# A change to a kernel

A Trainium2 kernel in Tile. Each change is traced through the code before it is run; then its result is given, and at the end why.

## The inputs

The reference program's inputs, by name, type and shape:

~~~text
L0_attn_x: float32 [1, 4096, 256]
L0_attn_Wq: float32 [256, 256]
L0_attn_bq: float32 [256]
L0_attn_Wk: float32 [256, 256]
L0_attn_bk: float32 [256]
L0_attn_Wv: float32 [256, 256]
L0_attn_bv: float32 [256]
L0_attn_Wo: float32 [256, 256]
L0_attn_bo: float32 [256]
L0_attn_dp_w1: float32 [256, 128]
L0_attn_dp_b1: float32 [128]
L0_attn_ln_g: float32 [128]
L0_attn_ln_b: float32 [128]
L0_attn_dp_w2: float32 [128, 1]
L0_attn_dp_b2: float32 [1]
L0_attn_g_w1: float32 [1, 16]
L0_attn_g_b1: float32 [16]
L0_attn_g_w2: float32 [16, 1]
L0_attn_g_b2: float32 [1]
L0_ffn_w_shared_in: float32 [256, 512]
L0_ffn_w_shared_out: float32 [256, 256]
L0_ffn_w1_shared: float32 [256, 512]
L0_ffn_w2: float32 [8, 256, 256]
L0_ffn_w_gate: float32 [256, 8]
L0_ffn_gate_bias: float32 [8]
L0_c: float32 [1, 256]
L0_wmod: float32 [256, 1536]
L1_attn_Wq: float32 [256, 256]
L1_attn_Wk: float32 [256, 256]
L1_attn_Wv: float32 [256, 256]
L1_attn_Wb: float32 [256, 4]
L1_attn_Wgamma: float32 [256, 4]
L1_attn_rot_logit: float32 [4]
L1_attn_conv_q: float32 [256, 4]
L1_attn_conv_k: float32 [256, 4]
L1_attn_conv_v: float32 [256, 4]
L1_attn_o_norm_w: float32 [64]
L1_attn_Wo: float32 [256, 256]
L1_attn_frac_conv_w: float32 [4, 256, 2]
L1_attn_frac_gate_w: float32 [256, 1]
L1_attn_frac_gate_b: float32 [1]
L1_attn_mixer_norm_w: float32 [256]
L1_ffn_weight_q: int8 [256, 256]
L1_ffn_weight_scale: float32 [256]
L1_ffn_bias: float32 [256]
L1_c: float32 [1, 256]
L1_wmod: float32 [256, 1536]
~~~

## The kernel

This version passes the check below. Parts that the changes do not touch are left out, as marked.

~~~python
from contextlib import ExitStack
import concourse.bass as bass
import concourse.tile as tile
from concourse import mybir
from concourse._compat import with_exitstack
F32 = mybir.dt.float32
F32R = mybir.dt.float32r
BF16 = mybir.dt.bfloat16
I8 = mybir.dt.int8
I32 = mybir.dt.int32
AF = mybir.ActivationFunctionType
ALU = mybir.AluOpType
AX = mybir.AxisListType
PSUM = bass.MemoryType.PSUM
P = 128
S = 4096
C = 256
NT = S // P
NB = S // 512
MASKED = -1e30
LN_EPS = 1e-5
V_N = 16 * 17 + 15
AHEAD = 4
HIGH = -4096
ROUND = 12582912.0
K_ID = 0
K_ONE = K_ID + P
K_RANK = K_ONE + 1
K_N = K_RANK + 8
C_QK = 0
C_KQ = C_QK + P
C_N = C_KQ + P
D_INC = 0
D_CH = D_INC + P
D_EYE = D_CH + 4
D_N = D_EYE + 16 * 32
LEAD = 26
RATE = 14 / 15
KEPT = 9
# ... lines 40 to 62 left out
class _Net:
    def __init__(self, ctx, tc, a, out):
        self.ctx, self.tc, self.nc, self.a, self.out = ctx, tc, tc.nc, a, out
        self.n = 0
    def t(self, pool, shape, tag, dt=F32, bufs=None):
        self.n += 1
        more = {} if bufs is None else {"bufs": bufs}
        return pool.tile(shape, dt, tag=tag, name=f"{tag}_{self.n}", **more)
    def rows(self, pool, vec, n, tag):
        t = self.t(pool, [P, n], tag)
        self.nc.sync.dma_start(out=t, in_=vec.partition_broadcast(P))
        return t
    def cols(self, pool, vec, n, tag):
        t = self.t(pool, [P, n], tag)
        self.nc.sync.dma_start(out=t, in_=vec.rearrange("(k p) -> p k", p=P))
        return t
    def weight(self, pool, w, n, tag):
        t = self.t(pool, [P, 2, n], tag)
        self.nc.sync.dma_start(out=t, in_=w.rearrange("(k p) n -> p k n", p=P))
        return t
    def power(self, pool, src, n, tag):
        r = self.t(pool, [P, n], tag)
        self.nc.gpsimd.tensor_tensor(r, src, self.mhalf[:, 0:n], ALU.pow)
        return r
    def normed(self, pool, srcs, width, tag):
        nc = self.nc
        st = self.t(pool, [P, 4, 6], tag + "st")
# ... lines 90 to 102 left out
    def transposed(self, psum, tag, src, outs, scale, bias):
        nc = self.nc
        for k in range(2):
            ps = self.t(psum, [P, 512], tag)
            for s in range(4):
                nc.tensor.transpose(
                    ps[:, s * P : (s + 1) * P], src[:, s, k * P : (k + 1) * P], self.ident
                )
            nc.scalar.activation(
                outs[k], ps, AF.Identity, bias=bias[:, k : k + 1], scale=scale[:, k : k + 1]
            )
    def mm(self, out, lhsT, rhs, start=True, skip=False):
        self.tc.keep_in_program_order(
            self.nc.tensor.matmul(out, lhsT, rhs, start=start, stop=True, skip_group_check=skip)
        )
    def setup(self):
        nc, a = self.nc, self.a
        self.const = cp = self.ctx.enter_context(self.tc.tile_pool(name="const", bufs=1))
        self.k = self.t(cp, [P, K_N], "k")
        nc.sync.dma_start(out=self.k, in_=a["const_k"])
        self.ident = self.k[:, K_ID : K_ID + P]
        self.identb = self.t(cp, [P, P], "identb", BF16)
# ... lines 125 to 127 left out
        with self.tc.tile_pool(name="modw", bufs=2) as wp, self.tc.tile_pool(
# ... lines 129 to 131 left out
    def modulation(self, layer, wp, pp):
# ... lines 133 to 142 left out
        ps = self.t(pp, [P, 8], "pc")
        for n, part in enumerate((0, 1, 3, 4)):
            for ch in range(2):
                for k in range(2):
                    nc.tensor.matmul(
                        ps[:, 2 * n + ch : 2 * n + ch + 1],
                        wm[:, k, part * C + ch * P : part * C + (ch + 1) * P],
                        sc[:, k : k + 1],
                        start=(k == 0),
                        stop=(k == 1),
                    )
        col = self.t(cp, [P, 8], f"col{layer}")
        nc.vector.tensor_copy(col, ps)
        for n, name in ((2, "ca"), (6, "cb")):
            nc.vector.tensor_scalar(col[:, n : n + 2], col[:, n : n + 2], 1.0, None, ALU.add)
        m["sa"], m["ca"], m["sb"], m["cb"] = (col[:, 2 * n : 2 * n + 2] for n in range(4))
        for part, name in ((2, "ga"), (5, "gb"), (3, "sbr"), (4, "cbr")):
            if layer == 0 and part in (3, 4):
                continue
            pr = self.t(pp, [P, C], "pr")
# ... lines 163 to 169 left out
            elif name == "cbr":
                nc.vector.tensor_scalar(row, pr, 1.0, None, ALU.add)
            else:
                g = self.t(wp, [P, C], "g")
                nc.vector.tensor_copy(g, pr)
# ... lines 175 to 177 left out
                ng = self.t(wp, [P, C], "ng")
                nc.vector.tensor_scalar(ng, g, -1.0, 0.25, ALU.mult, ALU.max)
                nc.vector.tensor_tensor(ng, ng, g, ALU.max)
                nc.vector.tensor_tensor(row, sign, ng, ALU.mult)
            m[name] = row
        return m
    def attention(self):
        nc, tc, a = self.nc, self.tc, self.a
        ap_ = self.ctx_attn
        self.vall = self.t(ap_, [P, NT, V_N], "vall")
        self.kts = [[self.t(ap_, [P, S], f"kt{i}{p}", F32R) for p in range(2)] for i in range(2)]
        for pair in self.kts:
            for kt in pair:
                nc.gpsimd.memset(kt.bitcast(F32), 1.0)
        nc.gpsimd.memset(self.vall, 1.0)
        dp = self.ctx.enter_context(tc.tile_pool(name="halves", bufs=1, space=bass.MemoryType.DRAM))
# ... lines 194 to 198 left out
        nc.gpsimd.dma_start(out=causal, in_=a["const_causal"])
        self.masks = []
        for at in (C_QK, C_KQ):
            four = self.t(wp, [P, 4, P], f"mask{at}", BF16)
            nc.vector.tensor_copy(four, causal[:, at : at + P].unsqueeze(1).to_broadcast([P, 4, P]))
            self.masks.append(four)
        self.mxs = [self.t(wp, [P, 4, 4, 2 + NB], f"mx{i}") for i in range(2)]
        for m in self.mxs:
            nc.gpsimd.memset(m, MASKED)
        with ExitStack() as c:
            e = c.enter_context
            self.qp = e(tc.tile_pool(name="q", bufs=AHEAD))
            self.pexp = e(tc.tile_pool(name="pexp", bufs=10))
            self.small = e(tc.tile_pool(name="asmall", bufs=2))
            self.ps_e = e(tc.tile_pool(name="ps_e", bufs=3, space=PSUM))
            self.ps_m = e(tc.tile_pool(name="ps_m", bufs=2, space=PSUM))
            self.ps_o = e(tc.tile_pool(name="ps_o", bufs=1, space=PSUM))
            self.interleave([(g, T if g % 2 == 0 else NB - 1 - T) for g in range(4) for T in range(NB)])
    def interleave(self, steps):
        halves = [2 * (4 * T + 3) for _, T in steps]
        start = [sum(halves[:k]) for k in range(len(steps) + 1)]
        order = []
        for k in range(len(steps)):
            order += [(k, False)] * 3 + ([(k - 1, True)] if k else []) + [(k, False)] * (halves[k] - 3)
        order.append((len(steps) - 1, True))
        need = [order.index((k, True)) + 1 for k in range(len(steps))]
        first = [order.index((k, False)) for k in range(len(steps))] + [len(order)]
        streams = {}
        self.q, done, due = {}, 0, 0.0
        def ahead(upto):
            nonlocal done
            while done < upto:
                k, _ = order[done]
                if k not in streams:
                    streams[k] = self.maxima(*steps[k], k)
                next(streams[k], None)
                done += 1
        self.load_keys(1)
        for k in range(AHEAD):
            self.load_queries(*steps[k])
        ahead(need[0])
        due, values, tail = float(done), None, None
        for i, (g, T) in enumerate(steps):
            if i and i + AHEAD - 1 < len(steps):
                self.load_queries(*steps[i + AHEAD - 1])
            if i in (9, 17):
                self.load_keys(g + 1)
            ahead(need[i])
            due = max(due, done)
            limit = first[min(i + AHEAD, len(steps))]
            main = self.weighted(g, T)
            for n in range(halves[i] // 2):
                for half in range(2):
                    made = next(main)
                    at = start[i] + 2 * n + half + 1
                    rates = [
                        (need[k] - due) / max(start[k] - 4 - at, 1)
                        for k in range(i + 1, min(i + AHEAD, len(steps)))
                    ]
                    due = min(due + max([0.0, *rates]), limit)
                    ahead(round(due))
                if tail is not None:
                    tail()
                    tail = None
                if values is not None:
                    tail = values()
                values = made
        tail = values()
        tail()
    def load_keys(self, g, b=None):
        cols = slice(0, S) if b is None else slice(512 * b, 512 * (b + 1))
        for h in range(4):
            pair, par = divmod(h, 2)
            r = 48 * (4 * g + h)
            self.nc.sync.dma_start(
                out=self.kts[g % 2][pair][64 * par : 64 * par + 48, cols].bitcast(F32),
                in_=self.kd[r : r + 48, cols],
            )
    def load_queries(self, g, T):
        cols = slice(512 * T, 512 * (T + 1))
        qs = [self.t(self.qp, [P, 512], f"q{pair}", F32R) for pair in range(2)]
        for h in range(4):
            pair, par = divmod(h, 2)
            r = 48 * (4 * g + h)
            self.nc.sync.dma_start(
                out=qs[pair][64 * par : 64 * par + 48, :].bitcast(F32), in_=self.qd[r : r + 48, cols]
            )
        self.q[g, T] = qs
    def attn_inputs(self):
        nc, tc, a = self.nc, self.tc, self.a
        m = self.mods[0]
        gate = self.t(self.ctx_attn, [P, NT], "gate")
        with tc.tile_pool(name="aw", bufs=1) as wp, tc.tile_pool(name="ain", bufs=2) as ip, tc.tile_pool(
            name="aps", bufs=8, space=PSUM
        ) as pp:
# ... lines 294 to 318 left out
            xs = a["L0_attn_x"].rearrange("o (n p) c -> p (o n) c", p=P)
            for b in range(NB):
                x4 = self.t(ip, [P, 4, C], "x4")
                nc.sync.dma_start(out=x4, in_=xs[:, 4 * b : 4 * b + 4, :])
                xn = self.normed(ip, [x4[:, s, :] for s in range(4)], C, "a")
                cols = slice(512 * b, 512 * (b + 1))
                hT = self.t(ip, [P, 2, 512], "hT")
                self.transposed(pp, "ps", xn, [hT[:, k, :] for k in range(2)], m["ca"], m["sa"])
# ... lines 327 to 329 left out
                ):
                    for ch in range(2):
                        ps = self.t(pp, [P, 512], "ps")
                        for k in range(2):
                            nc.tensor.matmul(
                                ps, w[:, k, ch * P : (ch + 1) * P], hT[:, k, :], start=(k == 0), stop=(k == 1)
                            )
                        full = self.t(ip, [P, 512], "full")
                        nc.scalar.activation(full, ps, AF.Identity, bias=bias[:, ch : ch + 1], scale=scale)
                        half = self.t(ip, [P, 2, 512], "half")
                        nc.vector.tensor_scalar(
                            half[:, 0, :].bitcast(I32), full.bitcast(I32), HIGH, None, ALU.bitwise_and
                        )
                        nc.gpsimd.tensor_tensor(half[:, 1, :], full, half[:, 0, :], ALU.subtract)
                        rows = dst[3 * P * ch : 3 * P * (ch + 1), cols].rearrange("(c i) n -> c i n", i=3)
                        for i, of in kinds:
                            nc.sync.dma_start(out=rows[:, i, :], in_=half[:, of, :])
                self.load_keys(0, b)
                for s2 in range(2):
                    ps = self.t(pp, [P, 2, C], "ps")
# ... lines 350 to 355 left out
                    for s in range(2):
                        nc.vector.tensor_tensor(
                            self.values(4 * b + 2 * s2 + s),
                            ps[:, s, :].rearrange("p (h d) -> p h d", d=16),
                            bv.rearrange("p (h d) -> p h d", d=16),
# ... lines 361 to 372 left out
                for s in range(4):
                    nc.tensor.transpose(pt[:, s * P : (s + 1) * P], hn[:, s, :], self.ident)
                gel = self.t(ip, [P, 512], "gel")
                nc.scalar.activation(gel, pt, AF.Gelu, bias=lnb, scale=lng)
                pd = self.t(pp, [16, 512], "ps")
                nc.tensor.matmul(pd, w2b, gel, start=True, stop=True)
                g16 = self.t(ip, [16, 512], "g16")
                nc.scalar.activation(g16, pd, AF.Gelu, bias=gbias, scale=gw1)
                pg = self.t(pp, [P, 4], "ps")
                for s in range(4):
                    nc.tensor.matmul(
                        pg[:, s : s + 1], g16[:, s * P : (s + 1) * P], gw2, start=True, stop=True
                    )
                nc.vector.tensor_copy(glog[:, 4 * b : 4 * b + 4], pg)
            nc.scalar.activation(gate, glog, AF.Tanh, bias=gb2)
            for n in range(NT):
                v = self.values(n)
                nc.gpsimd.tensor_scalar(v, v, gate[:, n : n + 1], 1.0, ALU.mult, ALU.mult)
    def values(self, n):
        return self.vall[:, n, 0 : 16 * 17].rearrange("p (h d) -> p h d", d=17)[:, :, 0:16]
    def maxima(self, g, T, k):
        nc = self.nc
        kts, qs = self.kts[g % 2], self.q[g, T]
        mx = self.mxs[k % 2]
        def logits(ps, pair, s, at, lo, w, masked=False):
            for par in range(2):
                rows = slice(64 * par, 64 * par + 48)
                self.mm(
                    ps[:, par, at : at + w],
                    qs[pair][rows, s * P : (s + 1) * P],
                    kts[pair][rows, lo : lo + w],
                    start=not masked,
                    skip=masked,
                )
        def largest(ps, pair, s, at, w, col):
            nc.vector.tensor_reduce(mx[:, 2 * pair : 2 * pair + 2, s, col], ps[:, :, at : at + w], AX.X, ALU.max)
        for pair in range(2):
            ps = self.t(self.ps_m, [P, 2, 512], "m")
            for par in range(2):
                self.mm(ps[:, par, :], self.identb, self.masks[0].rearrange("p s k -> p (s k)"), skip=True)
            for s in range(4):
                logits(ps, pair, s, P * s, 512 * T + P * s, P, masked=True)
            nc.vector.tensor_reduce(
                mx[:, 2 * pair : 2 * pair + 2, :, 0],
                ps.rearrange("p h (s k) -> p h s k", k=P),
                AX.X,
                ALU.max,
            )
            yield
            for group in ((1, 3), (2,)):
                ps = self.t(self.ps_m, [P, 2, 512], "m")
                at = 0
                for s in group:
                    logits(ps, pair, s, at, 512 * T, P * s)
                    at += P * s
                at = 0
                for s in group:
                    largest(ps, pair, s, at, P * s, 1)
                    at += P * s
                if T or (pair, group) != (1, (2,)):
                    yield
            for s in range(4):
                for ch in range(T):
                    ps = self.t(self.ps_m, [P, 2, 512], "m")
                    logits(ps, pair, s, 0, 512 * ch, 512)
                    largest(ps, pair, s, 0, 512, 2 + ch)
                    if (pair, s, ch) != (1, 3, T - 1):
                        yield
        nm = self.t(self.small, [P, 4, 4], "nm")
        nc.vector.tensor_reduce(nm, mx[:, :, :, 0 : 2 + T], AX.X, ALU.max, negate=True)
        pad = self.t(self.small, [P, 4, 4, 2], "pad")
        hi = pad[:, :, :, 0].rearrange("p s h -> p h s")
        nc.vector.tensor_scalar(hi.bitcast(I32), nm.bitcast(I32), HIGH, None, ALU.bitwise_and)
        nc.vector.tensor_tensor(pad[:, :, :, 1].rearrange("p s h -> p h s"), nm, hi, ALU.subtract)
        yield
        ps = self.t(self.ps_m, [P, 2, 512], "m")
        for s in range(4):
            self.mm(ps[0:8, 0, s * P : (s + 1) * P], pad[:, s].rearrange("p h z -> p (h z)"), self.ident)
        rows = self.t(self.small, [8, 512], "mrow")
        nc.scalar.copy(rows, ps[0:8, 0, :])
        for h in range(4):
            pair, par = divmod(h, 2)
            nc.sync.dma_start(
                out=qs[pair][64 * par + 48 : 64 * par + 50, :].bitcast(F32), in_=rows[2 * h : 2 * h + 2, :]
            )
        yield
    def weighted(self, g, T):
        nc = self.nc
        kts, qs = self.kts[g % 2], self.q.pop((g, T))
        po = self.t(self.ps_o, [P, 512], "o")
        units = [((j, 0, 512),) for j in range(4 * T)]
        units.append(tuple((4 * T + r, P * r, P) for r in range(4)))
        units.append(((4 * T, P, 384), (4 * T + 2, 384, P)))
        units.append(((4 * T + 1, 256, 256),))
        def times_values(n, es):
            at = 0
            for i, (j, lo, w) in enumerate(units[n]):
                for h in range(4):
                    head = 17 * (4 * g + h)
                    self.mm(
                        po[32 * h : 32 * h + 32, lo : lo + w],
                        self.vall[:, j, head : head + 32],
                        es[h][:, at : at + w],
                        start=(n == 0 and i == 0),
                        skip=True,
                    )
                at += w
            if n + 1 < len(units):
                return None
            ot = self.t(self.small, [P, 512], "ot")
            nc.scalar.copy(ot, po)
            return lambda: self.divided(g, T, ot)
        for n, unit in enumerate(units):
            masked = n == 4 * T
            width = sum(w for _, _, w in unit)
            es = []
            for pair in range(2):
                pss = [self.t(self.ps_e, [P, 512], "e") for par in range(2)]
                if masked:
                    for ps in pss:
                        self.mm(ps, self.identb, self.masks[1].rearrange("p s k -> p (s k)"), skip=True)
                at = 0
                for j, lo, w in unit:
                    for par in range(2):
                        rows = slice(64 * par, 64 * par + 50)
                        self.mm(
                            pss[par][:, at : at + w],
                            kts[pair][rows, j * P : (j + 1) * P],
                            qs[pair][rows, lo : lo + w],
                            start=not masked,
                            skip=masked,
                        )
                    at += w
                for ps in pss:
                    e = self.t(self.pexp, [P, 512], "e")
                    nc.scalar.activation(e[:, 0:width], ps[:, 0:width], AF.Exp)
                    es.append(e)
                yield lambda n=n, es=es: times_values(n, es)
    def divided(self, g, T, ot):
        nc = self.nc
        ps = self.t(self.ps_m, [P, 2, 512], "m")
        pt = ps[:, 0, :].rearrange("p (s h d) -> p s h d", h=4, d=32)
        for s in range(4):
            self.tc.keep_in_program_order(
                nc.tensor.transpose(pt[:, s].rearrange("p h d -> p (h d)"), ot[:, s * P : (s + 1) * P], self.ident)
            )
        rec = self.t(self.small, [P, 4, 4], "rec")
        nc.vector.reciprocal(rec, pt[:, :, :, 16])
        nc.vector.tensor_tensor(
            self.o[:, 4 * T : 4 * T + 4, 64 * g : 64 * (g + 1)].rearrange("p s (h d) -> p s h d", d=16),
            pt[:, :, :, 0:16],
            rec.unsqueeze(3).to_broadcast([P, 4, 4, 16]),
            ALU.mult,
        )
    def mixture(self):
        nc, tc = self.nc, self.tc
        with ExitStack() as c:
            e = c.enter_context
            self.mw = e(tc.tile_pool(name="mw", bufs=1))
            self.ms = e(tc.tile_pool(name="ms", bufs=2))
            self.pa = e(tc.tile_pool(name="mpa", bufs=4, space=PSUM))
            self.pb = e(tc.tile_pool(name="mpb", bufs=4, space=PSUM))
            self.mixture_weights()
            for f in self.before_experts(0):
                f()
            for b in range(NB):
                ahead = self.before_experts(b + 1) if b + 1 < NB else []
                slots = [0, 0, 1, 2, 3, 5, 7, 7, 9, 10, 10, 11, 12, 13, 14, 15, 16, 17]
                for n, f in enumerate(self.experts(b)):
                    f()
                    while ahead and slots[-len(ahead)] <= n:
                        ahead.pop(0)()
    def halves(self, full, high, low, ordered=True):
        nc = self.nc
        cut = self.t(self.ms, [P, 512], "cut")
        ins = nc.vector.tensor_scalar(cut.bitcast(I32), full.bitcast(I32), HIGH, None, ALU.bitwise_and)
        if ordered:
            self.dv(ins)
        nc.scalar.copy(high, cut)
        nc.gpsimd.tensor_tensor(low, full, cut, ALU.subtract)
    def mixture_weights(self):
        nc, a, wp = self.nc, self.a, self.mw
# ... lines 555 to 557 left out
        def load(b):
            nc.sync.dma_start(out=self.x[:, 4 * b : 4 * b + 4, :], in_=xs[:, 4 * b : 4 * b + 4, :])
# ... lines 560 to 570 left out
        for name, tag in (("L0_ffn_w_shared_in", "wsi"), ("L0_ffn_w1_shared", "w1s")):
# ... lines 572 to 574 left out
            for k in range(2):
                self.halves(full[:, k], t[:, 0, k], t[:, 1, k], ordered=False)
            w["in"].append(t)
        w["so"] = self.weight(wp, a["L0_ffn_w_shared_out"], C, "wso")
        nc.gpsimd.tensor_tensor(
# ... lines 580 to 583 left out
        for k in range(2):
            for e in range(0, 8, 2):
                es = slice(e, e + 2)
                full = self.t(self.ms, [P, 2, C], "w2f")
                nc.sync.dma_start(
                    out=full,
                    in_=a["L0_ffn_w2"][es, k * P : (k + 1) * P, :].rearrange("e p c -> p e c"),
                )
                nc.vector.tensor_tensor(full, full, gb2, ALU.mult)
# ... lines 593 to 596 left out
    def before_experts(self, b):
# ... lines 598 to 610 left out
        nm = self.t(sp, [P, 4], "nm")
        xn = self.t(sp, [P, 4, C], "xn", bufs=1)
        def biased(b):
            if b < NB:
                x4 = self.x[:, 4 * b : 4 * b + 4, :]
                nc.gpsimd.tensor_tensor(x4, x4, w["bo"].unsqueeze(1).to_broadcast([P, 4, C]), ALU.add)
        def attended(k):
            ps = self.t(self.pa, [P, 512], "a")
            for s in range(4):
                self.tp(ps[:, s * P : (s + 1) * P], self.o[:, 4 * b + s, k * P : (k + 1) * P], self.ident)
            nc.scalar.copy(oT[:, k, :], ps)
            if k == 0 and b == 0:
                biased(0)
        def projected(half):
            ps = self.t(self.pa, [P, 2, C], "a")
            for s2 in range(2):
                s = 2 * half + s2
                for k in range(2):
                    self.mma(ps[:, s2, :], oT[:, k, s * P : (s + 1) * P], w["o"][:, k, :], k, 2)
            xh = x4[:, 2 * half : 2 * half + 2, :]
            self.dv(nc.vector.tensor_tensor(xh, ps, xh, ALU.add))
            for s in (2 * half, 2 * half + 1):
                self.dv(nc.vector.bn_stats(st[:, s, :], x4[:, s, :]))
        def statistics():
            for s in range(4):
                self.dv(nc.vector.bn_aggr(mv[:, s, :], st[:, s, :]))
            ve = self.t(sp, [P, 4], "ve")
            self.dv(nc.vector.tensor_scalar(ve, mv[:, :, 1], LN_EPS, None, ALU.add))
            nc.gpsimd.tensor_tensor(rs, ve, self.mhalf[:, 0:4], ALU.pow)
            biased(b + 1)
        def applied():
            self.dv(nc.vector.scalar_tensor_tensor(nm, mv[:, :, 0], -1.0, rs, ALU.mult, ALU.mult))
            for s in range(4):
                nc.scalar.activation(
                    xn[:, s, :], x4[:, s, :], AF.Identity, bias=nm[:, s : s + 1], scale=rs[:, s : s + 1]
                )
        def by_channel(k):
            ps = self.t(self.pa, [P, 512], "a")
            for s in range(4):
                self.tp(ps[:, s * P : (s + 1) * P], xn[:, s, k * P : (k + 1) * P], self.ident)
            nc.scalar.activation(
                hT[:, k, :], ps, AF.Identity, bias=m["sb"][:, k : k + 1], scale=m["cb"][:, k : k + 1]
            )
            self.halves(hT[:, k], hs[:, 0, k], hs[:, 1, k])
        def wide(t):
            return t.unsqueeze(2).to_broadcast([P, 4, 8])
# ... lines 657 to 712 left out
        pieces = [
            lambda: attended(0),
            lambda: attended(1),
            lambda: projected(0),
            lambda: projected(1),
            statistics,
# ... lines 719 to 733 left out
        pieces = []
        def shared(x, rows):
            ps = self.t(self.pb, [P, C], "b")
            for k in range(2):
                self.mma(ps, hid0[:, k, rows], w["so"][:, k, :], k, 2)
            self.dv(nc.vector.tensor_tensor(x, ps, x, ALU.add))
# ... lines 740 to 761 left out
    def layer1(self):
        nc, tc, a = self.nc, self.tc, self.a
        with ExitStack() as c:
            e = c.enter_context
            self.wp = wp = e(tc.tile_pool(name="lw", bufs=1))
            self.sp = e(tc.tile_pool(name="ls", bufs=2))
            self.kept = e(tc.tile_pool(name="lk", bufs=KEPT))
            self.dp = e(tc.tile_pool(name="ld", bufs=2, space=bass.MemoryType.DRAM))
            self.pf = e(tc.tile_pool(name="lf", bufs=4, space=PSUM))
            self.pw = e(tc.tile_pool(name="lpw", bufs=1, space=PSUM))
# ... lines 772 to 783 left out
            def alone(b):
                while self.solved < b + 1:
                    next(front, None)
                    self.solving()
# ... lines 788 to 791 left out
            for at in back:
# ... lines 793 to 795 left out
                while ahead >= 1.0:
                    next(front, None)
                    ahead -= 1.0
    def stream(self, parts):
        waiting = []
        def later(n, f, quiet=False):
            waiting.append([n, f, quiet])
        def due(step):
            for w in waiting:
                w[0] -= step
            while any(w[0] <= 0 for w in waiting):
                w = next(w for w in waiting if w[0] <= 0)
                waiting.remove(w)
                w[1]()
                if not w[2]:
                    yield None
        for at in parts(later):
# ... lines 813 to 825 left out
        for src, lo, hi in (("Wb", 0, 4), ("Wgamma", 4, 8), ("frac_gate_w", 8, 9)):
# ... lines 827 to 867 left out
        for half in range(2):
# ... lines 869 to 909 left out
    def norm_block(self, b):
# ... lines 911 to 915 left out
        nm = self.t(sp, [P, 4], "nnm")
        def statistics(ss):
            for s in ss:
                self.dv(nc.vector.bn_stats(st[:, s, :], x4[:, s, :]))
            for s in ss:
                self.dv(nc.vector.bn_aggr(mv[:, s, :], st[:, s, :]))
        def roots():
            ve = self.t(sp, [P, 4], "nve")
            self.dv(nc.vector.tensor_scalar(ve, mv[:, :, 1], LN_EPS, None, ALU.add))
            nc.gpsimd.tensor_tensor(rs, ve, self.mhalf[:, 0:4], ALU.pow)
        def apply():
            self.dv(nc.vector.scalar_tensor_tensor(nm, mv[:, :, 0], -1.0, rs, ALU.mult, ALU.mult))
            self.xn = xn = self.t(sp, [P, 4, C], "nxn", bufs=1)
            for s in range(4):
                nc.scalar.activation(
                    xn[:, s, :], x4[:, s, :], AF.Identity, bias=nm[:, s : s + 1], scale=rs[:, s : s + 1]
                )
        return [lambda: statistics((0, 1)), lambda: statistics((2, 3)), roots, apply]
    def tp(self, out, src, ident):
        self.tc.keep_in_program_order(self.nc.tensor.transpose(out, src, ident))
    def dv(self, ins):
        self.tc.keep_in_program_order(ins)
    def mma(self, out, lhsT, rhs, k, n):
        self.tc.keep_in_program_order(
            self.nc.tensor.matmul(out, lhsT, rhs, start=(k == 0), stop=(k == n - 1))
        )
# ... lines 942 to 984 left out
        for par in range(2):
# ... lines 986 to 1035 left out
        def turned():
            t = self.t(sp, [P, 8, 64], "turned", bufs=1)
            self.dv(
                nc.vector.tensor_tensor(t[:, :, 0:32], by[0][:, :, :, 0], by[1][:, :, :, 1], ALU.subtract)
            )
            self.dv(nc.vector.tensor_tensor(t[:, :, 32:64], by[1][:, :, :, 0], by[0][:, :, :, 1], ALU.add))
            self.dv(nc.vector.tensor_tensor(rot8, rot8, t, ALU.add))
            kept["sq"] = t
            nc.scalar.activation(t, rot8, AF.Square)
# ... lines 1045 to 1062 left out
        for ch in range(2):
# ... lines 1064 to 1072 left out
        for ch in range(2):
# ... lines 1074 to 1091 left out
        def mixed():
            self.dv(nc.vector.scalar_tensor_tensor(mixer, mixer, rg, w["gmw"], ALU.mult, ALU.mult))
            x = self.x[:, 4 * b + s, :]
            nc.gpsimd.tensor_tensor(x, mixer, x, ALU.add)
# ... lines 1096 to 1102 left out
        ps = [self.t(self.pf, [P, 2, 2, P], "f") for _ in range(2)]
# ... lines 1104 to 1116 left out
    def products(self, n, later):
# ... lines 1118 to 1121 left out
        ps = [self.t(self.pf, [P, 2, P], "f") for _ in range(2)]
        for pair in range(2):
# ... lines 1124 to 1126 left out
        L = self.t(sp, [P, 4, P], "L", bufs=1)
        for par in range(2):
# ... lines 1129 to 1138 left out
    def solve(self, b, later):
        nc, sp, w, Ls = self.nc, self.sp, self.w, self.Ls
        T = self.t(sp, [P, 16, 32], "T", bufs=1)
        nc.scalar.copy(T.rearrange("p m r -> p (m r)"), w["masks"][:, D_EYE:])
        def column(j):
# ... lines 1144 to 1154 left out
            self.dv(nc.vector.tensor_tensor(below, below, step[:, 0:m, 0:n], ALU.subtract))
        def last():
            column(30)
            dU = self.t(self.dp, [4, 4, 4, 32, 32], "dU")
            for e in range(2):
                nc.sync.dma_start(
                    out=dU.rearrange("t c h (m e) r -> (t c h) m e r", e=2)[:, :, e, :],
                    in_=T[64 * e : 64 * e + 64],
                )
            for t in range(4):
                for c in range(4):
                    at = slice(32 * c, 32 * c + 32)
                    nc.sync.dma_start(
                        out=self.U[(4 * b + t) % 6][at, :, at], in_=dU[t, c].rearrange("h j r -> j h r")
                    )
            self.solved += 1
        def begin():
            self.columns = [lambda j=j: column(j) for j in range(30)] + [last]
        later(8, begin, quiet=True)
    def solving(self, n=2):
        for f in self.columns[:n]:
            f()
        self.columns = self.columns[n:]
# ... lines 1178 to 1198 left out
    def from_inverse(self, n):
        nc, kept = self.nc, self.tiles[n]
        U = self.U[n % 6]
        ps = self.t(self.pf, [P, 4, P], "f")
# ... lines 1203 to 1263 left out
        ps = [self.t(self.pf, [P, 2, P], "f") for _ in range(2)]
        for pair in range(2):
# ... lines 1266 to 1271 left out
        for par, ps in enumerate(ps):
# ... lines 1273 to 1318 left out
    def normed_outputs(self, n):
        nc, kept = self.nc, self.tiles[n]
        o = kept["o"]
        self.dv(
            nc.vector.tensor_tensor(
                o.rearrange("p (a b) d -> p b a d", b=2),
                kept.pop("po")[:, :, 0:128].rearrange("p b (a d) -> p b a d", d=64),
                kept.pop("ro").rearrange("p (a b) -> p b a", b=2).unsqueeze(3).to_broadcast([P, 2, 2, 64]),
                ALU.mult,
            )
        )
    def outputs_by_channel(self, n):
        nc, kept = self.nc, self.tiles[n]
        ps = self.t(self.pf, [P, 2, P], "f")
        for k in range(2):
            self.tp(ps[:, k, :], kept["o"][:, 2 * k : 2 * k + 2, :].rearrange("p h d -> p (h d)"), self.ident)
        oT = self.t(self.sp, [P, 2, P], "oT")
        nc.scalar.copy(oT, ps)
        kept["oT"] = oT
    def projected(self, n):
        kept = self.tiles[n]
        kept["px"] = ps = self.t(self.pf, [P, C], "f")
        for k in range(2):
            self.mma(ps, kept["oT"][:, k, :], self.w["o"][:, k, :], k, 2)
    def added(self, n):
        nc, sp, kept = self.nc, self.sp, self.tiles[n]
        x = self.x[:, n, :]
        self.dv(nc.vector.tensor_tensor(x, kept.pop("px"), x, ALU.add))
        st = self.t(sp, [P, 6], "yst")
        kept["mv"] = mv = self.t(sp, [P, 2], "ymv")
        self.dv(nc.vector.bn_stats(st, x))
        self.dv(nc.vector.bn_aggr(mv, st))
        ve = self.t(sp, [P, 1], "yve")
        nc.gpsimd.tensor_scalar(ve, mv[:, 1:2], LN_EPS, None, ALU.add)
        kept["rs"] = self.power(sp, ve, 1, "yrs")
    def moved(self, n):
        nc, sp, kept, m = self.nc, self.sp, self.tiles[n], self.mods[1]
        x = self.x[:, n, :]
        kept["y"] = y = self.t(sp, [P, C], "y", bufs=1)
        mean = kept.pop("mv")[:, 0:1]
        self.dv(nc.vector.scalar_tensor_tensor(y, x, mean, m["cbr"], ALU.subtract, ALU.mult))
        self.dv(nc.vector.scalar_tensor_tensor(y, y, kept.pop("rs"), m["sbr"], ALU.mult, ALU.add))
        nc.gpsimd.tensor_tensor(x, x, self.w["bgo"], ALU.add)
        am = self.t(sp, [P, 1], "am")
        self.dv(nc.vector.tensor_reduce(am, y, AX.X, ALU.max, apply_absolute_value=True))
        kept["xs"] = xs = self.t(sp, [P, 1], "xs", bufs=3)
        self.dv(nc.vector.tensor_scalar(xs, am, 1e-6, 1.0 / 127.0, ALU.max, ALU.mult))
    def rounded(self, n):
        nc, sp, kept = self.nc, self.sp, self.tiles[n]
        y = kept.pop("y")
        rq = self.t(sp, [P, 1], "rq")
        self.dv(nc.vector.reciprocal(rq, kept["xs"]))
        self.dv(nc.vector.tensor_scalar(y, y, rq, -128.0, ALU.mult, ALU.max))
        self.dv(nc.vector.tensor_scalar(y, y, 127.0, ROUND, ALU.min, ALU.add))
        kept["xq"] = xq = self.t(sp, [P, C], "xq", BF16)
        self.dv(nc.vector.tensor_scalar(xq, y, ROUND, None, ALU.subtract))
    def rounded_by_channel(self, n):
        nc, kept = self.nc, self.tiles[n]
        ps = self.t(self.pf, [P, 2, P], "f", BF16)
        for k in range(2):
            self.tp(ps[:, k, :], kept["xq"][:, k * P : (k + 1) * P], self.identb)
        kept["xT"] = xT = self.t(self.sp, [P, 2, P], "xT", BF16)
        nc.scalar.copy(xT, ps)
    def multiplied(self, n):
        kept = self.tiles[n]
        kept["pz"] = ps = self.t(self.pf, [P, C], "f")
        for k in range(2):
            self.mma(ps, kept["xT"][:, k, :], self.w["qT"][:, k, :], k, 2)
    def stored(self, n):
        nc, kept = self.nc, self.tiles.pop(n)
        x = self.x[:, n, :]
        z = self.t(self.sp, [P, C], "z", bufs=1)
        self.dv(
            nc.vector.scalar_tensor_tensor(z, kept["pz"], kept["xs"], self.w["wsg"], ALU.mult, ALU.mult)
        )
        nc.gpsimd.tensor_tensor(x, x, z, ALU.add)
        nc.sync.dma_start(out=self.out.rearrange("o (n p) c -> n p (o c)", p=P)[n], in_=x)
@with_exitstack
def two_layers(ctx: ExitStack, tc: tile.TileContext, a: dict, out: bass.AP):
    net = _Net(ctx, tc, a, out)
    net.setup()
    with tc.tile_pool(name="heads", bufs=1) as hp:
        net.o = net.t(hp, [P, NT, C], "o")
        with tc.tile_pool(name="attn", bufs=1) as ap_:
            net.ctx_attn = ap_
            net.attention()
        xp = ctx.enter_context(tc.tile_pool(name="x", bufs=1, side="right"))
        net.x = net.t(xp, [P, NT, C], "x")
        net.mixture()
    net.layer1()
_OUTS = [((1, S, C), "float32")]
def kernel(**inputs):
# ... lines 1411 to 1416 left out
    for name, v in given.items():
# ... lines 1418 to 1421 left out
        args[name] = nc.dram_tensor(
# ... lines 1423 to 1425 left out
    out = nc.dram_tensor("out_0_dram", shape, mybir.dt.from_np(_np.dtype(dtype)), kind="ExternalOutput").ap()
# ... lines 1427 to 1431 left out
~~~

## The check

Each version is built for the chip and then run in the instruction-level simulator with its race detector on. The run must end, and the outputs must be finite and agree with the reference within bounds. A version can fail by a data race, a semaphore race, a deadlock, NaN or inf, wrong values, a read of memory that it has not written, or a refusal by the build. The simulator fills memory that was never written with NaN and refuses most reads of bytes that still belong to an earlier tile. Tile gives a tile its slot at its first write; tiles of one tag take their slots in the order in which the code first writes them, while other ready work may be reordered; a deadlock over slots is found when the kernel is built.

## Change 1, to the kernel above

~~~diff
--- before.py
+++ after.py
@@ -213,7 +213,10 @@
             self.ps_e = e(tc.tile_pool(name="ps_e", bufs=3, space=PSUM))
             self.ps_m = e(tc.tile_pool(name="ps_m", bufs=2, space=PSUM))
             self.ps_o = e(tc.tile_pool(name="ps_o", bufs=1, space=PSUM))
-            self.interleave([(g, T if g % 2 == 0 else NB - 1 - T) for g in range(4) for T in range(NB)])
+            steps = [(0, T) for T in range(4)]
+            for g in range(3):
+                steps += [(g, 7), (g + 1, 0), (g, 6), (g + 1, 1), (g, 5), (g, 4), (g + 1, 2), (g + 1, 3)]
+            self.interleave(steps + [(3, T) for T in (7, 6, 5, 4)])
     def interleave(self, steps):
         halves = [2 * (4 * T + 3) for _, T in steps]
         start = [sum(halves[:k]) for k in range(len(steps) + 1)]
@@ -223,15 +226,18 @@
         order.append((len(steps) - 1, True))
         need = [order.index((k, True)) + 1 for k in range(len(steps))]
         first = [order.index((k, False)) for k in range(len(steps))] + [len(order)]
+        last = {g: max(i for i, step in enumerate(steps) if step[0] == g) for g, _ in steps}
+        lead = 4 + max(n - s for n, s in zip(need, start))
+        rate = len(order) / start[-1]
         streams = {}
-        self.q, done, due = {}, 0, 0.0
+        self.q, done = {}, 0
         def ahead(upto):
             nonlocal done
             while done < upto:
                 k, _ = order[done]
                 if k not in streams:
-                    streams[k] = self.maxima(*steps[k], k)
-                next(streams[k], None)
+                    streams[k] = iter(self.maxima(*steps[k], k))
+                next(streams[k])()
                 done += 1
         self.load_keys(1)
         for k in range(AHEAD):
@@ -241,30 +247,27 @@
         for i, (g, T) in enumerate(steps):
             if i and i + AHEAD - 1 < len(steps):
                 self.load_queries(*steps[i + AHEAD - 1])
-            if i in (9, 17):
-                self.load_keys(g + 1)
+            for of, at in last.items():
+                if at == i - 1 and of + 2 < 4:
+                    self.load_keys(of + 2)
             ahead(need[i])
             due = max(due, done)
             limit = first[min(i + AHEAD, len(steps))]
-            main = self.weighted(g, T)
-            for n in range(halves[i] // 2):
+            for n, (logits, made) in enumerate(self.weighted(g, T)):
                 for half in range(2):
-                    made = next(main)
+                    logits[half]()
                     at = start[i] + 2 * n + half + 1
-                    rates = [
-                        (need[k] - due) / max(start[k] - 4 - at, 1)
-                        for k in range(i + 1, min(i + AHEAD, len(steps)))
-                    ]
-                    due = min(due + max([0.0, *rates]), limit)
+                    soon = (need[i + 1] - due) / max(start[i + 1] - 4 - at, 1) if i + 1 < len(steps) else 0
+                    due = min(due + max(rate, min(2, at * rate + lead - due), soon), limit)
                     ahead(round(due))
-                if tail is not None:
-                    tail()
-                    tail = None
-                if values is not None:
-                    tail = values()
+                    if half and tail is not None:
+                        tail()
+                        tail = None
+                    if values is not None:
+                        tail = values(half) or tail
                 values = made
-        tail = values()
-        tail()
+        values(0)
+        values(1)()
     def load_keys(self, g, b=None):
         cols = slice(0, S) if b is None else slice(512 * b, 512 * (b + 1))
         for h in range(4):
@@ -394,68 +397,75 @@
         nc = self.nc
         kts, qs = self.kts[g % 2], self.q[g, T]
         mx = self.mxs[k % 2]
-        def logits(ps, pair, s, at, lo, w, masked=False):
-            for par in range(2):
-                rows = slice(64 * par, 64 * par + 48)
-                self.mm(
-                    ps[:, par, at : at + w],
-                    qs[pair][rows, s * P : (s + 1) * P],
-                    kts[pair][rows, lo : lo + w],
-                    start=not masked,
-                    skip=masked,
-                )
-        def largest(ps, pair, s, at, w, col):
-            nc.vector.tensor_reduce(mx[:, 2 * pair : 2 * pair + 2, s, col], ps[:, :, at : at + w], AX.X, ALU.max)
+        pieces = []
+        def add(pair, tiles, reduced, masked=False):
+            ps = []
+            def piece():
+                ps.append(self.t(self.ps_m, [P, 2, 512], "m"))
+                if masked:
+                    for par in range(2):
+                        self.mm(
+                            ps[0][:, par, :], self.identb, self.masks[0].rearrange("p s k -> p (s k)"), skip=True
+                        )
+                for s, at, lo, w in tiles:
+                    for par in range(2):
+                        rows = slice(64 * par, 64 * par + 48)
+                        self.mm(
+                            ps[0][:, par, at : at + w],
+                            qs[pair][rows, s * P : (s + 1) * P],
+                            kts[pair][rows, lo : lo + w],
+                            start=not masked,
+                            skip=masked,
+                        )
+                reduced(ps[0])
+            pieces.append(piece)
+        def largest(pair, s, at, w, col):
+            def reduced(ps):
+                nc.vector.tensor_reduce(
+                    mx[:, 2 * pair : 2 * pair + 2, s, col], ps[:, :, at : at + w], AX.X, ALU.max
+                )
+            return reduced
+        def diagonal(pair):
+            def reduced(ps):
+                nc.vector.tensor_reduce(
+                    mx[:, 2 * pair : 2 * pair + 2, :, 0],
+                    ps.rearrange("p h (s k) -> p h s k", k=P),
+                    AX.X,
+                    ALU.max,
+                )
+            return reduced
         for pair in range(2):
-            ps = self.t(self.ps_m, [P, 2, 512], "m")
-            for par in range(2):
-                self.mm(ps[:, par, :], self.identb, self.masks[0].rearrange("p s k -> p (s k)"), skip=True)
-            for s in range(4):
-                logits(ps, pair, s, P * s, 512 * T + P * s, P, masked=True)
-            nc.vector.tensor_reduce(
-                mx[:, 2 * pair : 2 * pair + 2, :, 0],
-                ps.rearrange("p h (s k) -> p h s k", k=P),
-                AX.X,
-                ALU.max,
-            )
-            yield
-            for group in ((1, 3), (2,)):
-                ps = self.t(self.ps_m, [P, 2, 512], "m")
-                at = 0
-                for s in group:
-                    logits(ps, pair, s, at, 512 * T, P * s)
-                    at += P * s
-                at = 0
-                for s in group:
-                    largest(ps, pair, s, at, P * s, 1)
-                    at += P * s
-                if T or (pair, group) != (1, (2,)):
-                    yield
+            add(pair, [(s, P * s, 512 * T + P * s, P) for s in range(4)], diagonal(pair), masked=True)
+            def both(ps, pair=pair):
+                largest(pair, 1, 0, P, 1)(ps)
+                largest(pair, 3, P, 3 * P, 1)(ps)
+            add(pair, [(1, 0, 512 * T, P), (3, P, 512 * T, 3 * P)], both)
+            add(pair, [(2, 0, 512 * T, 2 * P)], largest(pair, 2, 0, 2 * P, 1))
             for s in range(4):
                 for ch in range(T):
-                    ps = self.t(self.ps_m, [P, 2, 512], "m")
-                    logits(ps, pair, s, 0, 512 * ch, 512)
-                    largest(ps, pair, s, 0, 512, 2 + ch)
-                    if (pair, s, ch) != (1, 3, T - 1):
-                        yield
-        nm = self.t(self.small, [P, 4, 4], "nm")
-        nc.vector.tensor_reduce(nm, mx[:, :, :, 0 : 2 + T], AX.X, ALU.max, negate=True)
+                    add(pair, [(s, 0, 512 * ch, 512)], largest(pair, s, 0, 512, 2 + ch))
         pad = self.t(self.small, [P, 4, 4, 2], "pad")
-        hi = pad[:, :, :, 0].rearrange("p s h -> p h s")
-        nc.vector.tensor_scalar(hi.bitcast(I32), nm.bitcast(I32), HIGH, None, ALU.bitwise_and)
-        nc.vector.tensor_tensor(pad[:, :, :, 1].rearrange("p s h -> p h s"), nm, hi, ALU.subtract)
-        yield
-        ps = self.t(self.ps_m, [P, 2, 512], "m")
-        for s in range(4):
-            self.mm(ps[0:8, 0, s * P : (s + 1) * P], pad[:, s].rearrange("p h z -> p (h z)"), self.ident)
-        rows = self.t(self.small, [8, 512], "mrow")
-        nc.scalar.copy(rows, ps[0:8, 0, :])
-        for h in range(4):
-            pair, par = divmod(h, 2)
-            nc.sync.dma_start(
-                out=qs[pair][64 * par + 48 : 64 * par + 50, :].bitcast(F32), in_=rows[2 * h : 2 * h + 2, :]
-            )
-        yield
+        def halves():
+            nm = self.t(self.small, [P, 4, 4], "nm")
+            nc.vector.tensor_reduce(nm, mx[:, :, :, 0 : 2 + T], AX.X, ALU.max, negate=True)
+            hi = pad[:, :, :, 0].rearrange("p s h -> p h s")
+            nc.vector.tensor_scalar(hi.bitcast(I32), nm.bitcast(I32), HIGH, None, ALU.bitwise_and)
+            nc.vector.tensor_tensor(pad[:, :, :, 1].rearrange("p s h -> p h s"), nm, hi, ALU.subtract)
+        last = pieces[-1]
+        pieces[-1] = lambda: (last(), halves())
+        def queries():
+            ps = self.t(self.ps_m, [P, 2, 512], "m")
+            for s in range(4):
+                self.mm(ps[0:8, 0, s * P : (s + 1) * P], pad[:, s].rearrange("p h z -> p (h z)"), self.ident)
+            rows = self.t(self.small, [8, 512], "mrow")
+            nc.scalar.copy(rows, ps[0:8, 0, :])
+            for h in range(4):
+                pair, par = divmod(h, 2)
+                nc.sync.dma_start(
+                    out=qs[pair][64 * par + 48 : 64 * par + 50, :].bitcast(F32), in_=rows[2 * h : 2 * h + 2, :]
+                )
+        pieces.append(queries)
+        return pieces
     def weighted(self, g, T):
         nc = self.nc
         kts, qs = self.kts[g % 2], self.q.pop((g, T))
@@ -464,50 +474,58 @@
         units.append(tuple((4 * T + r, P * r, P) for r in range(4)))
         units.append(((4 * T, P, 384), (4 * T + 2, 384, P)))
         units.append(((4 * T + 1, 256, 256),))
-        def times_values(n, es):
-            at = 0
-            for i, (j, lo, w) in enumerate(units[n]):
+        def times_values(n, es, half):
+            parts, at = [], 0
+            for j, lo, w in units[n]:
+                parts.append((j, lo, w, at))
+                at += w
+            if len(parts) == 1:
+                j, lo, w, at = parts[0]
+                parts = [(j, lo, w // 2, at), (j, lo + w // 2, w // 2, at + w // 2)]
+            some = parts[: len(parts) // 2] if half == 0 else parts[len(parts) // 2 :]
+            for i, (j, lo, w, at) in enumerate(some):
                 for h in range(4):
                     head = 17 * (4 * g + h)
                     self.mm(
                         po[32 * h : 32 * h + 32, lo : lo + w],
                         self.vall[:, j, head : head + 32],
                         es[h][:, at : at + w],
-                        start=(n == 0 and i == 0),
+                        start=(n == 0 and i == 0 and half == 0),
                         skip=True,
                     )
-                at += w
-            if n + 1 < len(units):
+            if half == 0 or n + 1 < len(units):
                 return None
             ot = self.t(self.small, [P, 512], "ot")
             nc.scalar.copy(ot, po)
             return lambda: self.divided(g, T, ot)
-        for n, unit in enumerate(units):
+        def logits(n, es, pair):
             masked = n == 4 * T
-            width = sum(w for _, _, w in unit)
+            pss = [self.t(self.ps_e, [P, 512], "e") for _ in range(2)]
+            if masked:
+                for ps in pss:
+                    self.mm(ps, self.identb, self.masks[1].rearrange("p s k -> p (s k)"), skip=True)
+            at = 0
+            for j, lo, w in units[n]:
+                for par, ps in enumerate(pss):
+                    rows = slice(64 * par, 64 * par + 50)
+                    self.mm(
+                        ps[:, at : at + w],
+                        kts[pair][rows, j * P : (j + 1) * P],
+                        qs[pair][rows, lo : lo + w],
+                        start=not masked,
+                        skip=masked,
+                    )
+                at += w
+            for ps in pss:
+                e = self.t(self.pexp, [P, 512], "e")
+                nc.scalar.activation(e[:, 0:at], ps[:, 0:at], AF.Exp)
+                es.append(e)
+        for n in range(len(units)):
             es = []
-            for pair in range(2):
-                pss = [self.t(self.ps_e, [P, 512], "e") for par in range(2)]
-                if masked:
-                    for ps in pss:
-                        self.mm(ps, self.identb, self.masks[1].rearrange("p s k -> p (s k)"), skip=True)
-                at = 0
-                for j, lo, w in unit:
-                    for par in range(2):
-                        rows = slice(64 * par, 64 * par + 50)
-                        self.mm(
-                            pss[par][:, at : at + w],
-                            kts[pair][rows, j * P : (j + 1) * P],
-                            qs[pair][rows, lo : lo + w],
-                            start=not masked,
-                            skip=masked,
-                        )
-                    at += w
-                for ps in pss:
-                    e = self.t(self.pexp, [P, 512], "e")
-                    nc.scalar.activation(e[:, 0:width], ps[:, 0:width], AF.Exp)
-                    es.append(e)
-                yield lambda n=n, es=es: times_values(n, es)
+            yield (
+                [lambda n=n, es=es, pair=pair: logits(n, es, pair) for pair in range(2)],
+                lambda half, n=n, es=es: times_values(n, es, half),
+            )
     def divided(self, g, T, ot):
         nc = self.nc
         ps = self.t(self.ps_m, [P, 2, 512], "m")
~~~

### Trace

1. The diff, in order.
 - `attention`: new `steps` list, which reorders (g, T). This touches `kts`, `q` and `o` indices.
 - `interleave` head: `last`, `lead` and `rate` are added, `maxima` now returns a list wrapped in `iter`, and `next(streams[k])()` has no default.
 - `interleave` body: `load_keys(of + 2)` follows `last`. Logits come as two closures, and `values(half)` is called twice per unit.
 - `maxima`: pieces are closures using tags "m", "nm", "pad", "mrow". `pad` is made at creation.
 - `weighted`: `times_values` is split in two halves. `logits` uses ps_e tag "e" and pexp tag "e".

2. The steps list by index: 0-3 are (0,0..3). 4-11 are (0,7),(1,0),(0,6),(1,1),(0,5),(0,4),(1,2),(1,3). 12-19 repeat that for groups 1 and 2, and 20-27 for groups 2 and 3. 28-31 are (3,7),(3,6),(3,5),(3,4). Group 0 has T 0-7 once each, group 1 has 0,1,2,3 then 7,6,5,4, group 2 likewise, and group 3 gets 0-3 and 7-4. All 32 pairs occur once, so every slice of `self.o` is written once.

3. Are keys overwritten while still in use? `last` = {0: 9, 1: 17, 2: 25, 3: 31}. `at == i - 1` loads group 2 into `kts[0]` at i=10 and group 3 into `kts[1]` at i=18. The last reader of group 0 is step 9: its maxima finished at `ahead(need[9])` and its weighted logits were emitted during i=9. The deferred `values` reads `vall` and `es`, not `kts`. `of + 2 < 4` stops a load at i=26, and for group 3 `at == i - 1` never holds.

4. Are new keys read too early? Group 2's first step is 13. During i=9 the cap is `limit = first[13]`, and `while done < upto` stops before that entry. At i=10 the load is emitted before `ahead(need[10])`. Group 3's first step is 21; during i=17 the cap is `first[21]`, and the load comes at i=18. The rows written are 48 per head, so rows 48-49 keep the memset ones. The keys are neither late nor early.

5. Queries: steps 0-3 are loaded first, and iteration i loads step i+3 into the slot of step i-1 (AHEAD=4 slots per tag). Maxima for step k reads `self.q[g, T]` at creation. `first[min(i + AHEAD, ...)]` allows k up to i+3 only, which is loaded by then. `self.q.pop` runs on the first advance of `weighted`, after `ahead(need[i])` has created and finished stream i. No KeyError arises.

6. Does `next(streams[k])()` run out? Per pair there are 3 + 4T pieces, so both give 6 + 8T. T=0 gives 6, T=7 gives 62, and `halves` = 2(4T+3) gives 6 and 62. Wrapping `pieces[-1]` with `halves()` adds none; `queries` adds one. The order holds halves[k] False entries and one True. The True comes after all the False ones and after three of k+1. The counts match exactly, and the (k, True) entry lands on `queries`.

7. Closures: `add` takes `pair`, `tiles`, `reduced` as arguments, `largest` and `diagonal` likewise, and `both` binds `pair=pair`. `last` in `lambda: (last(), halves())` is assigned once. In `queries`, `pair, par` are local. Late binding does no harm.

8. `pad` is now named when the stream is created, before `nm` exists. Its slot comes at the first write, inside `halves()`. pad(k) is written by the last False, and read by `queries` after three pieces of k+1. Step k+1 has at least six pieces, so pad(k+1) is written later. Two slots are enough.

9. `mx` coverage: for T, columns 0 to 1+T are reduced. Column 0 comes from `diagonal`, column 1 for s=1,2,3, and columns 2+ch for every s. s=0 of column 1 is never written but holds MASKED from the memset. With T not monotone, could stale columns enter? All columns below 2+T are rewritten by the same step, and higher ones are not read. The two buffers alternate by k, and step k+2 starts after step k's reduction is emitted.

10. `po` halves. For T>0, unit 0 is (0,0,512) and splits into (0,0,256,0) and (0,256,256,256). `start` is true only for half 0, i=0, for each h, whose 32 rows form one quadrant. The Trainium skill's PSUM page says such a start clears the bits of the whole 2 KiB bank on that quadrant, and a later write without it overwrites clear elements. Half 1 therefore overwrites columns 256-511. For T=0, unit 0 has four parts: half 0 takes 0-127 and 128-255, half 1 the rest, with one start only.

11. The other units: unit 4T with four parts splits 2+2; unit 4T+1 splits (4T,128,384,at 0) and (4T+2,384,128,at 384); unit 4T+2 splits (4T+1,256,128,0) and (4T+1,384,128,128). The sums of columns are those of before, and `es` offsets follow.

12. Is `es` complete when read? Unit n's `values` runs during unit n+1, once both `logits[0]` and `logits[1]` of n have appended four tiles. The live pexp tiles are four of n plus at most four of n+1, eight in ten slots. After half 1 the four of n are released. `e[:, 0:at]` uses the final `at`, which equals the old `width`.

13. `po` has one slot. At unit 0 of step i+1, `values(0)` and `values(1)` finish step i, and the latter emits `nc.scalar.copy(ot, po)`. The new `po` is first written in unit 1 half 0, after that. The PE waits for this copy, and the copy waits for earlier PE work only. In unit 1 half 1, `tail()` runs `divided`; `values(half) or tail` keeps it through half 0. The shortest step has three units, so it always runs. At the end `values(0)`, then `values(1)()` gives step 31's `divided`; no tail is pending.

14. PSUM space: ps_e 3 banks, ps_m 2×2, ps_o 1, total 8, unchanged. `logits` takes two ps_e tiles, and the next pair's second waits for an exponential of the pair before, whose inputs are earlier on the PE. "m" tiles are written, reduced and released within one piece or within `divided`. No cycle shows.

15. Row-tile conflicts: par 0 uses rows from 0 and par 1 rows from 64, and they write `ps[:, 0]` and `ps[:, 1]`, or two separate ps_e tiles, hence separate banks. The mask matmul precedes each masked bank and `start=not masked` adds onto it. Operands, dtypes and engines are those of the removed code.

16. Pacing: `need[i + 1]` is guarded by `i + 1 < len(steps)`, `due` is clipped to an integer `limit`, and limits rise with i. `values` and `tail` still begin as None. The query-row DMA into rows 48-49 is emitted by `ahead(need[i])` before the weighted reads of rows 0-49.

17. Weighing: no printed line yields a fault. The riskiest new access is half 1 of unit 0 writing `po` without a start, closed by `start=(n == 0 and i == 0 and half == 0)` on the same bank and quadrant. Second is the reload of `kts[0]` at i=10, closed by `limit = first[...]`. Left-out lines are untouched by the diff. The forecast is that the version will pass.

Verdict before the run: it passes the check (chance of passing: 93 in 100).

### Result

The version passed the check. It also gave the right result on a Trainium2 chip.

## Why change 1 passed

A near version produced NaN or inf:

~~~text
NonfiniteError: a_6476_23371 has 3072 nan elements, 4.6875%
~~~

From that version to this one:

~~~diff
--- before.py
+++ after.py
@@ -261,9 +261,9 @@
                     due = min(due + max(rate, min(2, at * rate + lead - due), soon), limit)
                     ahead(round(due))
-                    if tail is not None and half == 1:
+                    if half and tail is not None:
                         tail()
                         tail = None
                     if values is not None:
-                        tail = values(half)
+                        tail = values(half) or tail
                 values = made
         values(0)
~~~

`tail` could most easily have been lost. At unit 0 of step i+1, `values(1)` finishes step i and returns the `self.divided(g, T, ot)` closure. At unit 1, half 0, `if half and tail is not None:` skips it, and `values(0)` returns None. `tail = values(half) or tail` keeps the closure until half 1, where `tail()` runs it.

The near version had `tail = values(half)`, so None replaced the closure. Every step has at least three units, so by the code 31 of 32 `divided` calls vanish and only the final `values(1)()` survives. `divided` is the printed writer of `self.o`, which `attended` later transposes. The `nan elements` in the message are likely those unwritten bytes. The name `a_6476` follows `name=f"{tag}_{self.n}"`, and tag "a" is that of PSUM tiles such as those in `attended`, `projected` and `by_channel`; 3072 at 4.6875% is out of 65536 elements, the size of such a tile. The message does not say which of the tiles of that tag it was, and its count of 3072 is not derived from the code. The two spellings of the `half` test are equivalent.

The passing kernel called `tail()` in the same unit just before `tail = values()`, so nothing could overwrite it. The deciding rule comes from the code.

The trace in hindsight. The forecast was right. Step 13 decided it: "`values(half) or tail` keeps it through half 0" is what the near version lacked. Step 2's count of 32 distinct pairs follows from the list alone, but its conclusion that every slice of `self.o` is written once holds only because each closure is kept. Recounted: pieces 6 + 8T against `halves`, `last` at 9, 17, 25 and 31, the caps at `first[13]` and `first[21]`, eight PSUM banks, and eight live `es` tiles in ten slots. The last step ranked the `po` half without a start and the key reload as riskiest and did not rank the held `tail`. The pass settles both for the simulator, and the chip run also gave the right result.

To carry over. When a deferred closure is held across a loop that now calls its producer twice per trip, trace each None return and check that it cannot overwrite a pending closure before the trip that runs it.
